# A change to a kernel

A Trainium2 kernel in raw Bass. Each change is traced through the code before it is run; then its result is given, and at the end why.

## The inputs

From the reference program:

~~~python
kernel_name = 'mk_perceiver_d2_seqx_r8_9ee1ab'
~~~

The reference program's inputs, by name, type and shape:

~~~text
x: float32 [4, 128, 128]
ctx_1024: float32 [4, 2048, 128]
mask_BxS2_ik1: int32 [4, 2048]
L0_xattn_Wq: float32 [128, 128]
L0_xattn_Wk: float32 [128, 128]
L0_xattn_Wv: float32 [128, 128]
L0_attn_kernel: float32 [3, 16, 128, 64]
L0_attn_WO: float32 [1, 1024, 128]
L0_ffn_gate_w: float32 [128, 8]
L0_ffn_gate_b: float32 [8]
L0_ffn_w1: float32 [8, 128, 256]
L0_ffn_b1: float32 [8, 256]
L0_ffn_w2: float32 [8, 256, 128]
L0_ffn_b2: float32 [8, 128]
L1_xattn_Wq: float32 [128, 128]
L1_xattn_Wk: float32 [128, 128]
L1_xattn_Wv: float32 [128, 128]
L1_xattn_lambda_q1: float32 [4]
L1_xattn_lambda_q2: float32 [4]
L1_xattn_lambda_k1: float32 [4]
L1_xattn_lambda_k2: float32 [4]
L1_attn_Wq: float32 [128, 128]
L1_attn_bq: float32 [128]
L1_attn_Wk: float32 [128, 128]
L1_attn_bk: float32 [128]
L1_attn_Wv: float32 [128, 128]
L1_attn_bv: float32 [128]
L1_attn_Wo: float32 [128, 128]
L1_attn_bo: float32 [128]
L1_attn_g1: float32 [128]
L1_attn_be1: float32 [128]
L1_attn_W1: float32 [128, 512]
L1_attn_b1: float32 [512]
L1_attn_W2: float32 [512, 128]
L1_attn_b2: float32 [128]
L1_attn_g2: float32 [128]
L1_attn_be2: float32 [128]
L1_ffn_Wg: float32 [32, 128]
L1_ffn_W_gate_up: float32 [32, 128, 64]
L1_ffn_W_down: float32 [32, 32, 128]
L1_ffn_Ws_gate_up: float32 [2, 128, 64]
L1_ffn_Ws_down: float32 [2, 32, 128]
~~~

## The kernel

This version passes the check below. Parts that the changes do not touch are left out, as marked.

~~~python
from contextlib import ExitStack
import concourse.bass as bass
from concourse import mybir
ALU = mybir.AluOpType
ACT = mybir.ActivationFunctionType
AX = mybir.AxisListType
F32 = mybir.dt.float32
BF16 = mybir.dt.bfloat16
I32 = mybir.dt.int32
NAMES = ['x', 'ctx_1024', 'mask_BxS2_ik1', 'L0_xattn_Wq', 'L0_xattn_Wk', 'L0_xattn_Wv', 'L0_attn_kernel',
         'L0_attn_WO', 'L0_ffn_gate_w', 'L0_ffn_gate_b', 'L0_ffn_w1', 'L0_ffn_b1', 'L0_ffn_w2', 'L0_ffn_b2',
         'L1_xattn_Wq', 'L1_xattn_Wk', 'L1_xattn_Wv', 'L1_xattn_lambda_q1', 'L1_xattn_lambda_q2',
# ... lines 13 to 16 left out
def build_program(nc, t, out):
    P = 128
    B, S, D = t['x'].shape
    T = B * S
    KEYS = t['ctx_1024'].shape[1]
    KC = KEYS // P
# ... lines 23 to 27 left out
    with ExitStack() as ctx:
        def sb(name, shape, dt=F32):
            return ctx.enter_context(nc.sbuf_tensor(name, shape, dt))
        def sem(name):
            return ctx.enter_context(nc.semaphore(name))
        ps = ctx.enter_context(nc.psum_tensor("ps", [P, 8, BANK], F32))
# ... lines 34 to 37 left out
        ident = sb("ident", [P, P])
# ... lines 39 to 43 left out
        minus_half = sb("minus_half", [P, 64])
        small_w = sb("small_w", [P, 5, D])
        wqk0, wv0_t, wk1_t, wv1_t, wq1_t = (small_w[:, i, :] for i in range(5))
        wide = sb("wide", [P, 16384])
# ... lines 48 to 77 left out
        E0 = t['L0_ffn_gate_w'].shape[1]
        HC0 = t['L0_ffn_w1'].shape[2] // P
# ... lines 80 to 83 left out
        h0_t = wide[:, 8192:16384].rearrange("p (i c) -> p i c", i=E0 * HC0)
# ... lines 85 to 91 left out
        b1_cols = sb("b1_cols", [P, BR0 + BR1])
# ... lines 93 to 97 left out
        gate_e = sb("gate_e", [P, B, E0])
        gate_sum = sb("gate_sum", [P, B])
        gate_r = sb("gate_r", [P, B])
        gates0 = sb("gates0", [P, B, E0])
        gates0_t = aux_t[0:E0, :]
        HH = 32
        HG = HH // 4
        ITEMS = B * HG
# ... lines 106 to 117 stand in the diff
        probs_d = (wide[:, 0:4096], weights[:, 0:4096])
        k_square = wide[:, 0:4096].bitcast(BF16)
        q_rows = wide[:, 4096:12288].bitcast(BF16)
        acc_sb = wide[:, 12288:13312].rearrange("p (i c) -> p i c", i=2)
        heads_d = wide[:, 13312:14464].rearrange("p (i v) -> p i v", v=VCOLS)
        q_parts = wide[:, 14464:15232].bitcast(BF16).rearrange("p (i c) -> p i c", i=3)
        shift_parts = wide[:, 15232:15424].bitcast(BF16).rearrange("p (i g c) -> p i g c", i=ITEMS, g=3)
        key_ring = work[:, 0:4096].bitcast(BF16).rearrange("p (i c) -> p i c", i=SLOTS)
# ... lines 126 to 132 stand in the diff
        of_j12 = small_d[:, 84:88]
        lam_prod = small_d[:, 104:112].rearrange("p (a f) -> p a f", a=2)
        lam_sum = small_d[:, 112:114]
        lam_exp = small_d[:, 114:116]
        neg_lam = small_d[:, 116:117]
        k_norms = small_d[0:HH, 120:136]
        k_norm = small_d[0:HH, 136:137]
        q_norm = small_d[0:HH, 137:138]
        bound_h = small_d[0:HH, 138:139]
# ... lines 142 to 145 left out
        den_r = small_d[:, 144:272]
# ... lines 147 to 162 left out
        qk_norm = wide[:, 3584:3712]
# ... lines 164 to 167 left out
        res1 = wide[:, 5264:5776].rearrange("p (b n) -> p b n", b=B)
        attn1 = wide[:, 5776:6288].rearrange("p (b n) -> p b n", b=B)
# ... lines 170 to 175 stand in the diff
        EC = E1 * I1 // P
        EPC = P // I1
# ... lines 178 to 227 left out
        x_done = sem("x_done")
# ... lines 229 to 249 left out
        cols_ready = sem("cols_ready")
# ... lines 251 to 254 left out
        gate_step = sem("gate_step")
        g0_trans = sem("g0_trans")
# ... lines 257 to 264 stand in the diff
        ksq_ready = sem("ksq_ready")
        kn_mm = sem("kn_mm")
# ... lines 267 to 275 left out
        bound_step = sem("bound_step")
        bound_trans = sem("bound_trans")
# ... lines 278 to 284 stand in the diff
        shift_mm = sem("shift_mm")
        shift_maxed = sem("shift_maxed")
        shift_step = sem("shift_step")
        shift_trans = sem("shift_trans")
        shift_rows = sem("shift_rows")
        ring_loaded = [sem(f"ring_loaded{i}") for i in range(SLOTS)]
# ... lines 291 to 297 stand in the diff
        comb_step = sem("comb_step")
        x_diff = sem("x_diff")
# ... lines 300 to 309 left out
        lin_step = sem("lin_step")
# ... lines 311 to 317 stand in the diff
        qn_ready = sem("qn_ready")
# ... lines 319 to 338 left out
        def norm_vector(dve, n, eps, src=x, dst=xn):
# ... lines 340 to 349 left out
            for b in range(B):
                nc.vector.tensor_scalar(dst[:, b, :], src[:, b, :], mean_var[:, b, 0:1], rstd[:, b:b + 1],
                                        ALU.subtract, ALU.mult).then_inc(ln_xn, 1)
        def norm_gpsimd(pool, n):
            pool.wait_ge(ln_step, 3 * n + 3)
            nc.gpsimd.tensor_tensor(rstd[:], var_eps[:], minus_half[:, 0:B], ALU.pow).then_inc(ln_rstd, 1)
        def norm_tensor(pe, n, src=xn):
# ... lines 357 to 364 left out
        def _(sp):
            sp.dma_start(x[:], t['x'].rearrange("b s f -> s b f")).then_inc(x_loaded, 16)
            ctx_d = t['ctx_1024'].rearrange("b (c p) f -> b p c f", p=P)
            for b in range(B):
                sp.dma_start(ctx_sb[:, b * KC:(b + 1) * KC, :], ctx_d[b]).then_inc(ctx_loaded[b], 16)
                if b >= 1:
                    sp.wait_ge(s0_masked, b)
                sp.dma_start(mask_sb, t['mask_BxS2_ik1'][b:b + 1, :].broadcast_to([P, KEYS]))\
                  .then_inc(mask_loaded, 16)
            sp.wait_ge(k_third, GROUPS)
            sp.dma_start(w_qkv.rearrange("p c (h d) -> p c h d", h=HEADS),
                         t['L0_attn_kernel'].rearrange("c h m d -> m c h d")).then_inc(attn0_loaded, 16)
            wo_d = t['L0_attn_WO'][0].rearrange("(d i two) m -> two d i m", i=PAIRS, two=2)
            for i in range(2):
                sp.dma_start(w_out0[DH * i:DH * (i + 1), :, :], wo_d[i]).then_inc(attn0_loaded, 16)
            sp.wait_ge(s1_mm, B)
# ... lines 381 to 408 stand in the diff
                sp.dma_start(dst, t['L1_attn_' + name]).then_inc(lin_loaded, 16)
            sp.dma_start(w2_1, t['L1_attn_W2'].rearrange("(k p) c -> p k c", p=P)).then_inc(lin_loaded, 16)
            for dst, name in ((b_qkv1[:, 0:D], 'bq'), (b_qkv1[:, D:2 * D], 'bk'), (b_qkv1[:, 2 * D:3 * D], 'bv'),
                              (b_out1, 'bo'), (b2_1, 'b2')):
                sp.dma_start(dst, t['L1_attn_' + name].rearrange("(a f) -> a f", a=1)).then_inc(lin_loaded, 16)
            for i, name in enumerate(('g1', 'be1', 'g2', 'be2')):
                sp.dma_start(affine[:, i, :], t['L1_attn_' + name].rearrange("(a f) -> a f", a=1).broadcast_to([P, D]))\
                  .then_inc(lin_loaded, 16)
            sp.dma_start(w_gate, t['L1_ffn_Wg']).then_inc(lin_loaded, 16)
            sp.wait_ge(pv_done, (ITEMS + 2) * QUADS)
            for i in range(2):
                half = gate_up[:, i, :].rearrange("p (e n) -> p e n", n=I1)
                cols = slice(I1 * i, I1 * (i + 1))
                sp.dma_start(half[:, 0:E1, :], t['L1_ffn_W_gate_up'][:, :, cols].rearrange("e c n -> c e n"))                  .then_inc(moe1_loaded, 16)
                sp.dma_start(half[:, E1:E1 + NS, :], t['L1_ffn_Ws_gate_up'][:, :, cols].rearrange("e c n -> c e n"))                  .then_inc(moe1_loaded, 16)
            sp.dma_start(down[:, 0:EC, :], t['L1_ffn_W_down'].rearrange("(m e) i c -> (e i) m c", m=EC)).then_inc(moe1_loaded, 16)
            sp.dma_start(down[0:NS * I1, EC, :], t['L1_ffn_Ws_down'].rearrange("e i c -> (e i) c")).then_inc(moe1_loaded, 16)
            sp.wait_ge(x_final, B)
            sp.dma_start(out.rearrange("b s f -> s b f"), x[:]).then_inc(stored, 16)
            sp.wait_ge(stored, 16)
        @block.gpsimd
        def _(pool):
            nc.gpsimd.memset(ident[:], 0.0).then_inc(ident_zero, 1)
            nc.gpsimd.memset(ident_h[:], 0.0).then_inc(ident_zero, 1)
            nc.gpsimd.memset(minus_half[:], -0.5).then_inc(half_ready, 1)
# ... lines 434 to 457 left out
            pool.wait_ge(x_done, 2 * B)
            pool.wait_ge(ln_rstd, 3)
            nc.gpsimd.memset(key_ring[KROWS:ROWS, :, :], 1.0).then_inc(ring_ones, 1)
            pool.wait_ge(ring_ones, 1)
            nc.gpsimd.memset(v_stage, 0.0).then_inc(stage_set, 1)
            pool.wait_ge(stage_set, 1)
            for i in range(2):
                nc.gpsimd.memset(v_stage[:, :, :, VCOLS * i + 8:VCOLS * i + 9], 1.0).then_inc(stage_set, 1)
            norm_gpsimd(pool, 3)
# ... lines 467 to 473 stand in the diff
                    pool.wait_ge(pv_done, b * (HG * QUADS) + (g + 1) * QUADS)
                    nc.gpsimd.tensor_copy(
                        v_stage[:, g % 2, :, 0:2 * VCOLS].rearrange("p c (i v) -> p c i v", i=2)[:, :, :, 0:8],
# ... lines 477 to 486 stand in the diff
        @block.scalar
        def _(act):
            for i, name in enumerate(('L0_xattn_Wq', 'L0_xattn_Wk', 'L0_xattn_Wv', 'L1_xattn_Wk',
# ... lines 490 to 535 left out
            nc.scalar.copy(b1_cols[:], ps[:, 1, 0:BR0 + BR1]).then_inc(cols_ready, 1)
# ... lines 537 to 559 left out
            probs1_out(B - 1)
# ... lines 561 to 582 stand in the diff
            act.wait_ge(q1_mm, 1)
            nc.scalar.copy(q_parts[:, 0, :], ps[:, 0, :]).then_inc(q1_part, 1)
# ... lines 585 to 596 stand in the diff
            nc.scalar.copy(wg_t, ps[:, 7, 0:E1]).then_inc(wg_ready, 1)
            act.wait_ge(lin_step, 1)
            nc.scalar.activation(qk_low, qk_low, ACT.Exp).then_inc(lin_exp, 1)
# ... lines 600 to 605 stand in the diff
            nc.scalar.copy(lin_t, ps[:, 6, :]).then_inc(lc_ready, 1)
            act.wait_ge(a1_trans, 1)
            nc.scalar.copy(attn1_t, ps[:, 5, :]).then_inc(a1_ready, 1)
            for k in range(FC):
                act.wait_ge(f1_mm, k + 1)
                nc.scalar.activation(h1_t[:, k, :], ps[:, k, :], ACT.Gelu, bias=b1_cols[:, BR0 + k:BR0 + k + 1])\
# ... lines 612 to 627 left out
        def _(dve):
# ... lines 629 to 651 left out
            def add_context(b):
                dve.wait_ge(s0_exp, b + 1)
                nc.vector.reciprocal(rsum0[:, b:b + 1], sum0[:, b:b + 1]).then_inc(s0_rsum, 1)
                dve.wait_ge(s0_rsum, b + 1)
                dve.wait_ge(y0_mm, b + 1)
                nc.vector.scalar_tensor_tensor(x[:, b, :], ps[:, 2, 0:D], rsum0[:, b:b + 1], x[:, b, :],
                                               ALU.mult, ALU.add).then_inc(x_done, 1)
            for b in range(B + 1):
# ... lines 660 to 669 left out
                    mask_max(b - 1)
# ... lines 671 to 677 stand in the diff
            nc.vector.tensor_reduce(of_j12, ident[:, 0:12].rearrange("p (a j) -> p j a", j=4), AX.X, ALU.add)\
              .then_inc(consts_d, 1)
            dve.wait_ge(rows_loaded, ROW_LOADS)
            nc.vector.tensor_tensor(lam_prod, lam_load[:, 0:4:2, :], lam_load[:, 1:4:2, :], ALU.mult).then_inc(lam_step, 1)
            dve.wait_ge(lam_step, 1)
            nc.vector.tensor_reduce(lam_sum, lam_prod, AX.X, ALU.add).then_inc(lam_step, 1)
# ... lines 684 to 687 left out
            def max_heads(b):
                dve.wait_ge(s1_mm, b + 1)
                nc.vector.tensor_reduce(max1[:, b, :], ps[:, 0:4, :].rearrange("p k (h c) -> p (k h) c", c=S),
                                        AX.X, ALU.max).then_inc(s1_max, 1)
                dve.wait_ge(s1_max, 2 * b + 1)
                nc.vector.tensor_scalar_mul(nmax1[:, b, :], max1[:, b, :], -SCALE0).then_inc(s1_max, 1)
            def normalise(b):
                dve.wait_ge(s1_exp, b + 1)
                nc.vector.reciprocal(rsum1[:, b, :], sum1[:, b, :]).then_inc(s1_norm, 1)
# ... lines 697 to 713 left out
            for b in range(B):
                dve.wait_ge(y1_mm, b + 1)
                nc.vector.tensor_tensor(x[:, b, :], x[:, b, :], ps[:, b, 0:D], ALU.add).then_inc(x_done, 1)
            dve.wait_ge(x_done, 2 * B)
            norm_vector(dve, 2, 1e-5)
            dve.wait_ge(consts, 3)
# ... lines 720 to 735 stand in the diff
            dve.wait_ge(picks0_step, 3)
# ... lines 737 to 743 stand in the diff
            dve.wait_ge(gate_exp, 1)
            nc.vector.reciprocal(gate_r[:], gate_sum[:]).then_inc(gate_step, 1)
            dve.wait_ge(gate_step, 3)
            nc.vector.tensor_tensor(gate_e[:], gate_e[:], gates0[:], ALU.mult).then_inc(gate_step, 1)
# ... lines 748 to 761 stand in the diff
                    nc.vector.scalar_tensor_tensor(x[:, b, :], ps[:, 4 + e % 2, b * D:(b + 1) * D],
                                                   gates0[:, b, e:e + 1], x[:, b, :], ALU.mult, ALU.add)\
                      .then_inc(x_moe, 1)
                for i in (0, 1):
                    dve.wait_ge(kn_mm, 2 * e + i + 1)
                    nc.vector.tensor_reduce(k_norms[:, 2 * e + i:2 * e + i + 1], ps[0:HH, 6 * i, :], AX.X, ALU.max)\
                      .then_inc(kn_max, 1)
            dve.wait_ge(kn_max, GROUPS)
            nc.vector.reduce_max(k_norm, k_norms, AX.X).then_inc(kn_all, 1)
            dve.wait_ge(lam_expd, 1)
            nc.vector.scalar_tensor_tensor(neg_lam, lam_exp[:, 0:1], -1.0, lam_exp[:, 1:2], ALU.mult, ALU.add)\
              .then_inc(lam_step, 1)
            dve.wait_ge(lam_step, 3)
# ... lines 775 to 780 stand in the diff
            left = xn[:].rearrange("p b f -> p (b f)")
# ... lines 782 to 787 left out
            for j in range(4):
                nc.vector.tensor_scalar(q_masked[:, :, :, j, :], q_parts.rearrange("p i (b c) -> p i b c", b=B),
                                        of_j[:, j:j + 1], None, ALU.mult).then_inc(q_masked_ready, 1)
            dve.wait_ge(qn_mm, 1)
            nc.vector.reduce_max(q_norm, ps[0:HH, 1, :], AX.X).then_inc(bound_step, 1)
            dve.wait_ge(kn_all, 1)
            dve.wait_ge(bound_step, 1)
            nc.vector.tensor_tensor(bound_h, q_norm, k_norm, ALU.mult).then_inc(bound_step, 1)
            dve.wait_ge(bound_trans, 1)
            nc.vector.reduce_max(bound, ps[0:1, 2, 0:HH], AX.X).then_inc(bound_step, 1)
# ... lines 798 to 801 left out
            with dve.If(is_safe < 1):
                with dve.Fori(0, B) as b:
                    for h in range(HH):
                        dve.wait_ge(shift_mm, b * HH + (h + 1 + 4 * SLOTS))
                        nc.vector.tensor_reduce(shift_max[:, bass.ds(b * HH + h, 1)],
                                                ps[:, 4 * (h % 2):4 * (h % 2) + 4, :].rearrange("p k c -> p (k c)"),
                                                AX.X, ALU.max, negate=True).then_inc(shift_maxed, 1)
                dve.wait_ge(shift_maxed, B * HH + 2)
# ... lines 810 to 815 left out
                nc.vector.tensor_copy(shift_parts[:, :, 1, :], l_v).then_inc(shift_step, 1)
# ... lines 817 to 823 stand in the diff
                        q_rows[KROWS:ROWS, n * BANK:(n + 1) * BANK].rearrange("p (j c) -> p j c", j=4),
                        ps[0:12, n % 2, 0:S].unsqueeze(1).to_broadcast([12, 4, S]),
                        of_j12[0:12, :].unsqueeze(2).to_broadcast([12, 4, S]), ALU.mult).then_inc(shift_rows, 1)
# ... lines 827 to 849 stand in the diff
            dve.wait_ge(kv_ready, 1)
# ... lines 851 to 853 left out
            nc.vector.tensor_scalar(qk_low, q_k, 0.0, None, ALU.min).then_inc(lin_step, 1)
            dve.wait_ge(lin_exp, 1)
            nc.vector.tensor_scalar_add(qk_low, qk_low, -1.0).then_inc(lin_step, 1)
            dve.wait_ge(lin_step, 2)
            nc.vector.scalar_tensor_tensor(qk1, q_k, 0.0, qk_low, ALU.max, ALU.add).then_inc(lin_step, 1)
# ... lines 859 to 865 stand in the diff
            dve.wait_ge(kv_ready, 2)
            nc.vector.tensor_tensor(kv_diag.rearrange("p b (h c) -> p b h c", c=DH1),
                                    ps[:, 4, :].rearrange("p (b h c) -> p b h c", b=B, c=DH1),
                                    of_eight.unsqueeze(1).unsqueeze(3).to_broadcast([P, B, HEADS1, DH1]), ALU.mult)\
              .then_inc(kv_ready, 1)
            dve.wait_ge(lo_mm, 1)
            nc.vector.tensor_tensor(res1, xn[:], ps[:, 7, :].rearrange("p (b n) -> p b n", b=B), ALU.add).then_inc(lin_step, 1)
            dve.wait_ge(lin_step, 7)
            norm_vector(dve, 5, 1e-12, res1, attn1)
            def affine_vector(n, i):
                dve.wait_ge(ln_xn, B * (n + 1))
                nc.vector.tensor_tensor(attn1 if i == 0 else res1, attn1 if i == 0 else res1,
                                        affine[:, i, :].unsqueeze(1).to_broadcast([P, B, D]), ALU.mult).then_inc(lin_step, 1)
                dve.wait_ge(lin_step, 8 + i)
                nc.vector.tensor_tensor(attn1 if i == 0 else res1, attn1 if i == 0 else res1,
                                        affine[:, i + 1, :].unsqueeze(1).to_broadcast([P, B, D]), ALU.add).then_inc(lin_step, 1)
            affine_vector(5, 0)
            dve.wait_ge(lin_step, 9)
            dve.wait_ge(f2_mm, 1)
            nc.vector.tensor_tensor(qk_res, attn1, ps[:, 4, :].rearrange("p (b n) -> p b n", b=B), ALU.add).then_inc(f2_res, 1)
# ... lines 886 to 888 left out
            dve.wait_ge(lin_step, 11)
            nc.vector.tensor_tensor(x[:], x[:], res1, ALU.add).then_inc(x_lin, 1)
            dve.wait_ge(x_lin, 1)
            norm_vector(dve, 7, 1e-5)
            nc.vector.tensor_copy(spread.rearrange("p (e i) -> p e i", i=I1),
                                  ident[0:E1, 0:E1].unsqueeze(2).to_broadcast([E1, E1, I1])).then_inc(spread_ready, 1)
# ... lines 895 to 909 left out
            nc.vector.tensor_tensor(gate1, gate1, struck1, ALU.mult).then_inc(g1_step, 1)
            dve.wait_ge(g1_step, 5)
            nc.vector.tensor_reduce(gsum1, gate1, AX.X, ALU.add).then_inc(g1_step, 1)
            dve.wait_ge(g1_step, 6)
            nc.vector.reciprocal(grec1, gsum1).then_inc(g1_step, 1)
            dve.wait_ge(g1_step, 7)
            nc.vector.tensor_tensor(gate1, gate1, grec1.unsqueeze(2).to_broadcast([P, B, E1]), ALU.mult).then_inc(g1_step, 1)
            for m in range(EC + 1):
                rows = P if m < EC else NS * I1
                dve.wait_ge(silu_ready, m + 1)
                dst = hid1_t[0:rows, m * T:(m + 1) * T]
                if m < EC:
                    nc.vector.tensor_tensor(silu[m % 2], silu[m % 2], ps[:, 3 + 3 * (m % 2), :], ALU.mult).then_inc(hid_half, 1)
                    dve.wait_ge(hid_half, m + 1)
                    nc.vector.tensor_tensor(dst, silu[m % 2], ps[:, 4 + 3 * (m % 2), :], ALU.mult).then_inc(hid_step, 1)
                else:
                    nc.vector.scalar_tensor_tensor(dst, silu[m % 2][0:rows, :], 1.0 / NS, ps[0:rows, 3 + 3 * (m % 2), :],
                                                   ALU.mult, ALU.mult).then_inc(hid_step, 1)
            for b in range(B):
                dve.wait_ge(down_mm, b + 1)
                nc.vector.tensor_tensor(x[:, b, :], x[:, b, :], ps[:, b, 0:D], ALU.add).then_inc(x_final, 1)
        @block.tensor
        def _(pe):
# ... lines 933 to 938 left out
            nc.tensor.transpose(ps[:, 1, 0:D], raw_w[:, 5, :], ident[:]).then_inc(small_mm, 1)
# ... lines 940 to 989 left out
            for b in range(B + 1):
                if b < B:
                    for j in range(GB):
                        n = GB * b + j
                        transpose_group(n)
                        if j >= 1:
                            if j == 1 and b >= 2:
                                pe.wait_ge(x_done, b - 1)
# ... lines 998 to 1006 left out
            nc.tensor.transpose(ps[:, 1, 0:BR0 + BR1], b1_rows[:], ident[0:BR0 + BR1, 0:BR0 + BR1]).then_inc(cols_mm, 1)
            norm_tensor(pe, 1)
            pe.wait_ge(attn0_loaded, 48)
            pe.wait_ge(cols_ready, 1)
# ... lines 1011 to 1076 left out
            for b in range(B):
                nc.tensor.matmul(ps[:, 0, b * E0:(b + 1) * E0], xn_t[:, b * S:(b + 1) * S], gate_w[:],
                                 start=True, stop=False)
                mm = nc.tensor.matmul(ps[:, 0, b * E0:(b + 1) * E0], ones_row[:], gate_b[:], start=False, stop=True)
            mm.then_inc(lg0_mm, 1)
# ... lines 1082 to 1094 stand in the diff
                    for k in range(HC0):
                        mm = nc.tensor.matmul(ps[:, 4 + e % 2, b * D:(b + 1) * D], h0_t[:, HC0 * e + k, b * S:(b + 1) * S],
                                              w2_0[:, e, k, :], start=(k == 0), stop=(k == HC0 - 1))
# ... lines 1098 to 1129 left out
            pe.wait_ge(q1_square, 1)
# ... lines 1131 to 1147 stand in the diff
                            for n in range(4):
                                mm = nc.tensor.matmul(ps[:, 4 * (h % 2) + n, :],
                                                      q_rows[0:KROWS, bass.ds(b * (HG * BANK) + (g * BANK + j * S), S)],
                                                      key_ring[0:KROWS, g % SLOTS, n * BANK:(n + 1) * BANK],
                                                      start=True, stop=True)
                            mm.then_inc(shift_mm, 1)
                pe.wait_ge(shift_step, 4)
                for n in range(ITEMS):
                    if n >= 2:
                        pe.wait_ge(shift_rows, n - 1)
# ... lines 1158 to 1221 stand in the diff
            for b in range(B):
                nc.tensor.matmul(ps[:, b, 0:3 * D], xn_t[:, b * S:(b + 1) * S], w_qkv1, start=True, stop=False)
                mm = nc.tensor.matmul(ps[:, b, 0:3 * D], ones_row[:], b_qkv1, start=False, stop=True)
            mm.then_inc(lin_mm, 1)
            pe.wait_ge(lin_step, 6)
            for b in range(B):
                tr = nc.tensor.transpose(ps[:, 5, b * S:(b + 1) * S], qk1[:, b, 0:D], ident[:])
# ... lines 1229 to 1245 left out
            pe.wait_ge(lin_step, 9)
# ... lines 1247 to 1311 left out
~~~

## The check

Each version is built for the chip and then run in the instruction-level simulator with its race detector on. The run must end, and the outputs must be finite and agree with the reference within bounds. A version can fail by a data race, a semaphore race, a deadlock, NaN or inf, wrong values, a read of memory that it has not written, or a refusal by the build. The simulator fills memory that was never written with NaN and refuses most reads of bytes that still belong to an earlier tile.

## Change 1, to the kernel above

~~~diff
--- before.py
+++ after.py
@@ -106,12 +106,19 @@
         PAIRS_QK = ((0, 0), (0, 1), (1, 0), (1, 1), (0, 2), (2, 0))
         KROWS = 16 * len(PAIRS_QK)
         ROWS = KROWS + 12
+        RING_LOADS = 16 * len(PAIRS_QK)
         SCALE1 = 0.5
-        UNITS = ((0, 3), (3, 3), (6, 2), (8, 3), (11, 3), (14, 2))
-        NU = len(UNITS)
+        UNIT = 2
+        NBUF = 3
+        UNITS = []
+        for g in range(HG):
+            UNITS.append([(c, UNIT) for c in range(0, KC, UNIT)])
+            if g % 4 == 3:
+                UNITS[g][-1:] = [(KC - 2, 1), (KC - 1, 1)]
+        UNIT0 = [sum(len(u) for u in UNITS[:g]) for g in range(HG + 1)]
+        NU = UNIT0[HG]
         QUADS = KC // 4
-        QUAD_OF = [(c + n - 1) // 4 for c, n in UNITS]
-        UNIT_OF = [max(k for k, (c, n) in enumerate(UNITS) if c <= 4 * w + 3) for w in range(QUADS)]
+        GI = 4
         SLOTS = 4
         VCOLS = 9
         LIMIT = 64.0
@@ -126,7 +133,6 @@
         q_masked = work[:, 4096:7168].bitcast(BF16).rearrange("p (i b j c) -> p i b j c", i=3, b=B, j=4)
         v_stage = work[:, 7168:8192].rearrange("p (i c v) -> p i c v", i=2, c=KC)
         small_d = small_w.rearrange("p i f -> p (i f)")
-        fold = small_d[:, 0:32]
         of_half = small_d[:, 32:64]
         of_half_h = small_d[:, 64:80].bitcast(BF16)
         of_j = small_d[:, 80:84]
@@ -170,6 +176,7 @@
         attn1_t = wide[:, 6288:6800]
         h1_t = wide[:, 6800:8848].rearrange("p (k c) -> p k c", k=FC)
         qk_rs = wide[:, 8848:8976]
+        qk_root = wide[:, 8976:9104]
         qk_res = qk1.rearrange("p b n -> p (b n)")[:, 0:512].rearrange("p (b n) -> p b n", b=B)
         E1, I1 = t['L1_ffn_W_down'].shape[0:2]
         NS = t['L1_ffn_Ws_down'].shape[0]
@@ -257,8 +264,7 @@
         g0_ready = sem("g0_ready")
         b2_mm = sem("b2_mm")
         h0_mm = sem("h0_mm")
-        h0_even = sem("h0_even")
-        h0_odd = sem("h0_odd")
+        h0_relu = sem("h0_relu")
         e0_mm = sem("e0_mm")
         x_moe = sem("x_moe")
         consts_d = sem("consts_d")
@@ -278,7 +284,7 @@
         safe_ready = sem("safe_ready")
         q_masked_ready = sem("q_masked_ready")
         q_rows_zero = sem("q_rows_zero")
-        q_rows_loaded = sem("q_rows_loaded")
+        q_rows_loaded = [sem(f"q_rows_loaded{i}") for i in range(SLOTS)]
         ring_ones = sem("ring_ones")
         stage_set = sem("stage_set")
         shift_loaded = [sem(f"shift_loaded{i}") for i in range(SLOTS)]
@@ -291,7 +297,7 @@
         scores_mm = sem("scores_mm")
         exp_done = sem("exp_done")
         pv_done = sem("pv_done")
-        acc_copied = sem("acc_copied")
+        acc_added = sem("acc_added")
         staged = sem("staged")
         fold_mm = sem("fold_mm")
         folded = sem("folded")
@@ -311,7 +317,7 @@
         lin_exp = sem("lin_exp")
         lin_v = sem("lin_v")
         lin_sq = sem("lin_sq")
-        lin_pow = sem("lin_pow")
+        lin_root = sem("lin_root")
         kv_mm = sem("kv_mm")
         kv_ready = sem("kv_ready")
         qn_trans = sem("qn_trans")
@@ -381,28 +387,43 @@
             sp.dma_start(w1_0.rearrange("p e k c -> p e (k c)"), t['L0_ffn_w1'].rearrange("e c h -> c e h"))\
               .then_inc(ffn0_loaded, 16)
             sp.dma_start(w2_0, t['L0_ffn_w2'].rearrange("e (k p) c -> p e k c", p=P)).then_inc(ffn0_loaded, 16)
-            sp.wait_ge(q_masked_ready, 4)
-            for g in range(HG):
-                for r, (part, _) in enumerate(PAIRS_QK):
-                    dst = q_rows[16 * r:16 * (r + 1), :].rearrange("p (b g c) -> p b g c", b=B, g=HG)[:, :, g, :]
-                    src = q_masked[16 * g:16 * (g + 1), part, :, :, :].rearrange("p b j c -> p b (j c)")
-                    sp.dma_start(dst, src).then_inc(q_rows_loaded, 16)
             def load_keys(b, g, loaded):
                 for r, (_, part) in enumerate(PAIRS_QK):
                     sp.dma_start(key_ring[16 * r:16 * (r + 1), g % SLOTS, :],
                                  k_parts[16 * g:16 * (g + 1), part, bass.ds(b * KEYS, KEYS)])\
                       .then_inc(loaded[g % SLOTS], 16)
+            sp.wait_ge(x_done, 2 * B)
+            for g in range(SLOTS):
+                load_keys(0, g, ring_loaded)
+            sp.wait_ge(q_masked_ready, 4)
+            for g in range(HG):
+                if g >= SLOTS:
+                    sp.wait_ge(q_rows_loaded[g % SLOTS], RING_LOADS)
+                for r, (part, _) in enumerate(PAIRS_QK):
+                    dst = q_rows[16 * r:16 * (r + 1), :].rearrange("p (b g c) -> p b g c", b=B, g=HG)[:, :, g, :]
+                    src = q_masked[16 * g:16 * (g + 1), part, :, :, :].rearrange("p b j c -> p b (j c)")
+                    sp.dma_start(dst, src).then_inc(q_rows_loaded[g % SLOTS], 16)
             sp.wait_ge(safe_ready, 1)
             is_safe = sp.value_load(safe)
             with sp.If(is_safe < 1):
+                for i in range(SLOTS):
+                    sp.wait_ge(ring_loaded[i], RING_LOADS)
                 with sp.Fori(0, B) as b:
                     for g in range(HG):
                         sp.wait_ge(shift_mm, b * HH + (4 * g + 4))
                         load_keys(b, g, shift_loaded)
-                sp.wait_ge(shift_mm, B * HH + 4 * SLOTS)
-            with sp.Fori(0, B) as b:
+                for g in range(SLOTS):
+                    sp.wait_ge(shift_mm, B * HH + 4 * (g + 1))
+                    load_keys(0, g, shift_loaded)
+            for g in range(SLOTS, HG):
+                sp.wait_ge(scores_mm, UNIT0[g - SLOTS + 1])
+                load_keys(0, g, ring_loaded)
+            with sp.Fori(1, B) as b:
                 for g in range(HG):
-                    sp.wait_ge(scores_mm, b * (HG * NU) + (g + 1) * NU)
+                    if g < SLOTS:
+                        sp.wait_ge(scores_mm, (b - 1) * NU + UNIT0[g - SLOTS + 1 + HG])
+                    else:
+                        sp.wait_ge(scores_mm, b * NU + UNIT0[g - SLOTS + 1])
                     load_keys(b, g, ring_loaded)
             for dst, name in ((w_qkv1[:, 0:D], 'Wq'), (w_qkv1[:, D:2 * D], 'Wk'), (w_qkv1[:, 2 * D:3 * D], 'Wv'),
                               (w_out1, 'Wo'), (w1_1, 'W1')):
@@ -467,7 +488,7 @@
             pool.wait_ge(x_moe, B * (E0 + 1))
             pool.wait_ge(ln_rstd, 4)
             pool.wait_ge(stage_set, 3)
-            nc.gpsimd.memset(q_rows[KROWS:ROWS, :], 0.0).then_inc(q_rows_zero, 1)
+            nc.gpsimd.memset(wide[KROWS:ROWS, 4096:8192], 0.0).then_inc(q_rows_zero, 1)
             pool.wait_ge(q_rows_zero, 1)
             with pool.Fori(0, B) as b:
                 for g in range(HG):
@@ -477,10 +498,6 @@
                         v1[:, bass.ds(b * KC, KC), 16 * g:16 * (g + 1)].rearrange("p c (i v) -> p c i v", i=2))\
                       .then_inc(staged, 1)
             norm_gpsimd(pool, 4)
-            pool.wait_ge(lin_step, 5)
-            for i in range(2):
-                nc.gpsimd.tensor_tensor(qk_rs[:, 64 * i:64 * (i + 1)], qk_norm[:, 64 * i:64 * (i + 1)], minus_half[:],
-                                        ALU.pow).then_inc(lin_pow, 1)
             norm_gpsimd(pool, 5)
             norm_gpsimd(pool, 6)
             norm_gpsimd(pool, 7)
@@ -561,22 +578,23 @@
             act.wait_ge(s1_mm, B)
             nc.scalar.activation(k_square, k_parts[:, 0, :], ACT.Square).then_inc(ksq_ready, 1)
             norm_scalar(act, 2)
-            def relu_even(i):
+            def relu(i):
                 act.wait_ge(h0_mm, i + 1)
                 nc.scalar.activation(h0_t[:, i, :], ps[:, 1 + i % 3, :], ACT.Relu, bias=b1_cols[:, i:i + 1])\
-                  .then_inc(h0_even, 1)
-            relu_even(0)
-            relu_even(2)
+                  .then_inc(h0_relu, 1)
+            for i in range(3):
+                relu(i)
             act.wait_ge(gate_step, 1)
             for b in range(B):
                 ex = nc.scalar.activation(gate_e[:, b, :], logits0[:, b, 0:E0], ACT.Exp, bias=ntop0[:, b:b + 1],
                                           accum_out=gate_sum[:, b:b + 1])
             ex.then_inc(gate_exp, 1)
-            relu_even(4)
+            for i in range(3, 6):
+                relu(i)
             act.wait_ge(g0_trans, 1)
             nc.scalar.copy(gates0_t, ps[0:E0, 7, :]).then_inc(g0_ready, 1)
-            for i in range(6, E0 * HC0, 2):
-                relu_even(i)
+            for i in range(6, E0 * HC0):
+                relu(i)
             act.wait_ge(lam_step, 2)
             nc.scalar.activation(lam_exp, lam_sum, ACT.Exp).then_inc(lam_expd, 1)
             norm_scalar(act, 3)
@@ -585,12 +603,15 @@
             nc.scalar.activation(aux_t[:], ps[:, 0, :], ACT.Square).then_inc(q1_square, 1)
             with act.Fori(0, B) as b:
                 for g in range(HG):
-                    for k, (c, n) in enumerate(UNITS):
-                        act.wait_ge(scores_mm, b * (HG * NU) + (NU * (g + SLOTS) + k + 1))
-                        act.wait_ge(pv_done, b * (HG * QUADS) + (QUADS * (g + 1) + QUAD_OF[k] + 1))
+                    for k, (c, n) in enumerate(UNITS[g]):
+                        u = UNIT0[g] + k
+                        act.wait_ge(scores_mm, b * NU + (u + 1))
+                        if c % 4 == 0:
+                            act.wait_ge(pv_done, b * (HG * QUADS) + (QUADS * (g + 1) + c // 4 + 1))
+                        bank = UNIT * (u % NBUF)
                         half = probs_d[c // 8]
                         nc.scalar.activation(half[:, (c % 8) * BANK:(c % 8 + n) * BANK],
-                                             ps[:, 3 * (k % 2):3 * (k % 2) + n, :].rearrange("p k c -> p (k c)"),
+                                             ps[:, bank:bank + n, :].rearrange("p k c -> p (k c)"),
                                              ACT.Exp, scale=SCALE1).then_inc(exp_done, 1)
             norm_scalar(act, 4)
             act.wait_ge(wg_trans, 1)
@@ -600,6 +621,8 @@
             act.wait_ge(lin_step, 3)
             nc.scalar.copy(v1s, ps[:, 0:4, 2 * D:3 * D]).then_inc(lin_v, 1)
             nc.scalar.activation(qk_sq, qk1, ACT.Square).then_inc(lin_sq, 1)
+            act.wait_ge(lin_step, 5)
+            nc.scalar.activation(qk_root, qk_norm, ACT.Sqrt).then_inc(lin_root, 1)
             act.wait_ge(qn_trans, 1)
             nc.scalar.copy(qn_t, ps[:, 5, :]).then_inc(qn_ready, 1)
             act.wait_ge(lc_mm, 1)
@@ -671,7 +694,6 @@
                 if b >= 1:
                     add_context(b - 1)
             dve.wait_ge(x_done, B)
-            nc.vector.tensor_reduce(fold, ident[:].rearrange("p (a r) -> p r a", r=32), AX.X, ALU.add)
             nc.vector.tensor_reduce(of_half, ident[:].rearrange("p (h c) -> p h c", c=4), AX.X, ALU.add)
             nc.vector.tensor_reduce(of_half_h, ident[:].rearrange("p (h c) -> p h c", c=4), AX.X, ALU.max)
             nc.vector.tensor_reduce(of_j, ident[:].rearrange("p (a j c) -> p j a c", j=4, c=4), AX.XY, ALU.add)
@@ -720,16 +742,10 @@
             dve.wait_ge(lg0_mm, 1)
             nc.vector.tensor_copy(logits0[:, :, 0:E0], ps[:, 0, 0:B * E0].rearrange("p (b e) -> p b e", b=B))\
               .then_inc(picks0_step, 1)
-            def relu_odd(i):
-                dve.wait_ge(h0_mm, i + 1)
-                nc.vector.tensor_scalar(h0_t[:, i, :], ps[:, 1 + i % 3, :], b1_cols[:, i:i + 1], 0.0,
-                                        ALU.add, ALU.max).then_inc(h0_odd, 1)
             dve.wait_ge(picks0_step, 1)
             for b in range(B):
                 mx = nc.vector.max(top0[:, b, :], logits0[:, b, 0:E0])
             mx.then_inc(picks0_step, 1)
-            dve.wait_ge(cols_ready, 1)
-            relu_odd(1)
             dve.wait_ge(picks0_step, 2)
             nc.vector.tensor_scalar_mul(ntop0[:], top0[:, :, 0], -1.0).then_inc(gate_step, 1)
             nc.vector.tensor_copy(picks0[:, :, 0:2], top0[:, :, 0:2]).then_inc(picks0_step, 1)
@@ -737,7 +753,6 @@
             for b in range(B):
                 mr = nc.vector.match_replace(struck0[:, b, :], picks0[:, b, :], logits0[:, b, :], NEVER)
             mr.then_inc(picks0_step, 1)
-            relu_odd(3)
             dve.wait_ge(picks0_step, 4)
             nc.vector.tensor_tensor(gates0[:], struck0[:, :, 0:E0], logits0[:, :, 0:E0], ALU.not_equal)\
               .then_inc(gate_step, 1)
@@ -748,14 +763,11 @@
             dve.wait_ge(gate_step, 4)
             nc.vector.tensor_tensor(gates0[:], gate_e[:], gate_r[:].unsqueeze(2).to_broadcast([P, B, E0]), ALU.mult)\
               .then_inc(gate_step, 1)
-            relu_odd(5)
             dve.wait_ge(gate_step, 5)
             dve.wait_ge(b2_mm, 1)
             for b in range(B):
                 nc.vector.tensor_tensor(x[:, b, :], x[:, b, :], ps[:, 7, b * D:(b + 1) * D], ALU.add).then_inc(x_moe, 1)
             for e in range(E0):
-                if 2 * e + 7 < E0 * HC0:
-                    relu_odd(2 * e + 7)
                 dve.wait_ge(e0_mm, e + 1)
                 for b in range(B):
                     dve.wait_ge(x_moe, B * e + b + 1)
@@ -775,6 +787,7 @@
             nc.vector.tensor_scalar_add(neg_lam, neg_lam, -0.8).then_inc(lam_step, 1)
             dve.wait_ge(x_moe, B * (E0 + 1))
             norm_vector(dve, 3, 1e-5)
+            nc.vector.memset(wide[KROWS:ROWS, 8192:12288], 0.0).then_inc(q_rows_zero, 1)
             dve.wait_ge(q1_part, 1)
             dve.wait_ge(q1_square, 1)
             dve.wait_ge(ln_trans, 4)
@@ -817,7 +830,7 @@
                 dve.wait_ge(shift_step, 3)
                 nc.vector.tensor_tensor(shift_parts[:, :, 2, :], l_v, shift_parts[:, :, 1, :], ALU.subtract)\
                   .then_inc(shift_step, 1)
-                dve.wait_ge(q_rows_zero, 1)
+                dve.wait_ge(q_rows_zero, 2)
                 for n in range(ITEMS):
                     dve.wait_ge(shift_trans, n + 1)
                     nc.vector.tensor_tensor(
@@ -827,23 +840,34 @@
             with dve.Fori(0, B) as b:
                 for g in range(HG):
                     dve.wait_ge(pv_done, b * (HG * QUADS) + QUADS * (g + 3))
-                    nc.vector.tensor_copy(acc_sb[:, g % 2, :], ps[:, 6, :]).then_inc(acc_copied, 1)
-                    dve.wait_ge(fold_mm, b * HG + (g + 1))
-                    nc.vector.tensor_copy(heads_d[:, bass.ds(b * HH + 4 * g, 4), :],
-                                          ps[:, 7, 0:4 * VCOLS].rearrange("p (j v) -> p j v", j=4)).then_inc(folded, 1)
-            dve.wait_ge(folded, ITEMS + 1)
-            num = heads_d[:, :, 0:8]
-            nc.vector.reciprocal(den_r, heads_d[:, :, 8]).then_inc(comb_step, 1)
-            dve.wait_ge(comb_step, 1)
-            nc.vector.tensor_tensor(num, num, den_r.unsqueeze(2).to_broadcast([P, B * HH, 8]), ALU.mult)\
-              .then_inc(comb_step, 1)
-            dve.wait_ge(comb_step, 2)
-            by_head = x[:].rearrange("p b (h v) -> p (b h) v", v=8)
-            nc.vector.scalar_tensor_tensor(by_head, heads_d[:, 1:B * HH:2, 0:8], neg_lam, by_head, ALU.mult, ALU.add)\
-              .then_inc(comb_step, 1)
-            dve.wait_ge(comb_step, 3)
-            nc.vector.tensor_tensor(by_head, heads_d[:, 0:B * HH:2, 0:8], by_head, ALU.add).then_inc(x_diff, 1)
-            dve.wait_ge(x_diff, 1)
+                    acc = acc_sb[32 * (g % GI):32 * (g % GI + 1), g // GI, :]
+                    for n in range(4):
+                        tile_n = ps[32 * n:32 * (n + 1), 6 + g % 2, :]
+                        if n == 0:
+                            nc.vector.tensor_copy(acc, tile_n).then_inc(acc_added, 1)
+                        else:
+                            dve.wait_ge(acc_added, b * (HG * 4) + (4 * (g + 2) + n))
+                            nc.vector.tensor_tensor(acc, acc, tile_n, ALU.add).then_inc(acc_added, 1)
+                    if g % GI == GI - 1:
+                        dve.wait_ge(fold_mm, b * (HG // GI) + (g // GI + 1))
+                        nc.vector.tensor_copy(heads_d[:, bass.ds(b * HH + 4 * GI * (g // GI), 4 * GI), :],
+                                              ps[:, 7, 0:4 * GI * VCOLS].rearrange("p (h v) -> p h v", v=VCOLS))\
+                          .then_inc(folded, 1)
+                dve.wait_ge(folded, b * (HG // GI) + (HG // GI + 1))
+                heads_b = heads_d[:, bass.ds(b * HH, HH), :]
+                den_b = den_r[:, bass.ds(b * HH, HH)]
+                nc.vector.reciprocal(den_b, heads_b[:, :, 8]).then_inc(comb_step, 1)
+                dve.wait_ge(comb_step, b * 3 + 1)
+                nc.vector.tensor_tensor(heads_b[:, :, 0:8], heads_b[:, :, 0:8],
+                                        den_b.unsqueeze(2).to_broadcast([P, HH, 8]), ALU.mult).then_inc(comb_step, 1)
+                dve.wait_ge(comb_step, b * 3 + 2)
+                x_b = x[:, bass.ds(b, 1), :].rearrange("p a (h v) -> p (a h) v", v=8)
+                by_half = heads_b[:, :, 0:8].rearrange("p (h i) v -> p h i v", i=2)
+                nc.vector.scalar_tensor_tensor(x_b, by_half[:, :, 1, :], neg_lam, x_b, ALU.mult, ALU.add)\
+                  .then_inc(comb_step, 1)
+                dve.wait_ge(comb_step, b * 3 + 3)
+                nc.vector.tensor_tensor(x_b, by_half[:, :, 0, :], x_b, ALU.add).then_inc(x_diff, 1)
+            dve.wait_ge(x_diff, B)
             norm_vector(dve, 4, 1e-5)
             nc.vector.tensor_reduce(of_eight, ident[:].rearrange("p (h c) -> p h c", c=DH1), AX.X, ALU.add)\
               .then_inc(kv_ready, 1)
@@ -859,7 +883,15 @@
             dve.wait_ge(lin_sq, 1)
             by_head = "p b (h c) -> p (b h) c"
             nc.vector.tensor_reduce(qk_norm, qk_sq.rearrange(by_head, c=DH1), AX.X, ALU.add).then_inc(lin_step, 2)
-            dve.wait_ge(lin_pow, 2)
+            dve.wait_ge(lin_root, 1)
+            nc.vector.reciprocal(qk_rs, qk_root).then_inc(lin_root, 1)
+            dve.wait_ge(lin_root, 2)
+            nc.vector.scalar_tensor_tensor(qk_root, qk_rs, -0.5, qk_rs, ALU.mult, ALU.mult).then_inc(lin_root, 1)
+            dve.wait_ge(lin_root, 3)
+            nc.vector.tensor_tensor(qk_root, qk_root, qk_norm, ALU.mult).then_inc(lin_root, 1)
+            dve.wait_ge(lin_root, 4)
+            nc.vector.scalar_tensor_tensor(qk_rs, qk_root, 1.5, qk_rs, ALU.add, ALU.mult).then_inc(lin_root, 1)
+            dve.wait_ge(lin_root, 5)
             nc.vector.tensor_tensor(qk1.rearrange(by_head, c=DH1), qk1.rearrange(by_head, c=DH1),
                                     qk_rs.unsqueeze(2).to_broadcast([P, 2 * B * HEADS1, DH1]), ALU.mult).then_inc(lin_step, 1)
             dve.wait_ge(kv_mm, 1)
@@ -1082,13 +1114,11 @@
             pe.wait_ge(ffn0_loaded, 32)
             def hidden(i):
                 if i >= 3:
-                    last = i - 3
-                    pe.wait_ge(h0_even if last % 2 == 0 else h0_odd, last // 2 + 1)
+                    pe.wait_ge(h0_relu, i - 2)
                 nc.tensor.matmul(ps[:, 1 + i % 3, :], w1_0[:, i // HC0, i % HC0, :], xn_t[:], start=True, stop=True)\
                   .then_inc(h0_mm, 1)
             def expert(e):
-                pe.wait_ge(h0_even, e + 1)
-                pe.wait_ge(h0_odd, e + 1)
+                pe.wait_ge(h0_relu, HC0 * (e + 1))
                 if e >= 2:
                     pe.wait_ge(x_moe, B * e)
                 for b in range(B):
@@ -1131,17 +1161,18 @@
             nc.tensor.matmul(ps[0:HH, 1, :], of_half, aux_t[:], start=True, stop=True).then_inc(qn_mm, 1)
             pe.wait_ge(bound_step, 2)
             nc.tensor.transpose(ps[0:1, 2, 0:HH], bound_h, ident[0:HH, 0:HH]).then_inc(bound_trans, 1)
-            pe.wait_ge(q_rows_zero, 1)
-            pe.wait_ge(q_rows_loaded, 16 * HG * len(PAIRS_QK))
+            pe.wait_ge(q_rows_zero, 2)
             pe.wait_ge(ring_ones, 1)
             pe.wait_ge(safe_ready, 1)
             is_safe = pe.value_load(safe)
             with pe.If(is_safe < 1):
                 pe.sem_inc(shift_maxed, 2)
                 pe.sem_inc(shift_mm, 4 * SLOTS)
+                for i in range(SLOTS):
+                    pe.wait_ge(q_rows_loaded[i], HG // SLOTS * RING_LOADS)
                 with pe.Fori(0, B) as b:
                     for g in range(HG):
-                        pe.wait_ge(shift_loaded[g % SLOTS], (b * (HG // SLOTS) + (g // SLOTS + 1)) * (16 * len(PAIRS_QK)))
+                        pe.wait_ge(shift_loaded[g % SLOTS], (b * (HG // SLOTS) + (g // SLOTS + 1)) * RING_LOADS)
                         for j in range(4):
                             h = 4 * g + j
                             pe.wait_ge(shift_maxed, b * HH + (h + 1))
@@ -1158,64 +1189,71 @@
                     nc.tensor.matmul(ps[0:12, n % 2, 0:S], shift_parts[:, n, :, :].rearrange("p g c -> p (g c)"),
                                      ident_h[:], start=True, stop=True).then_inc(shift_trans, 1)
                 pe.wait_ge(shift_rows, ITEMS)
-            pe.sem_inc(scores_mm, NU * SLOTS)
-            pe.sem_inc(exp_done, 2)
+                for i in range(SLOTS):
+                    pe.wait_ge(shift_loaded[i], (B * (HG // SLOTS) + 1) * RING_LOADS)
+            pe.sem_inc(exp_done, NBUF)
             pe.sem_inc(pv_done, 2 * QUADS)
-            pe.sem_inc(acc_copied, 1)
+            pe.sem_inc(acc_added, 2 * 4)
             pe.sem_inc(folded, 1)
-            def score_unit(b, g, k):
-                if k == 0:
-                    pe.wait_ge(ring_loaded[g % SLOTS], (b * (HG // SLOTS) + (g // SLOTS + 1)) * (16 * len(PAIRS_QK)))
-                pe.wait_ge(exp_done, b * (HG * NU) + (NU * g + k + 1))
-                c, n = UNITS[k]
+            def score_unit(b, u):
+                g = max(i for i in range(HG) if UNIT0[i] <= u)
+                c, n = UNITS[g][u - UNIT0[g]]
+                if c == 0:
+                    pe.wait_ge(q_rows_loaded[g % SLOTS], (g // SLOTS + 1) * RING_LOADS)
+                    pe.wait_ge(ring_loaded[g % SLOTS], (b * (HG // SLOTS) + (g // SLOTS + 1)) * RING_LOADS)
+                pe.wait_ge(exp_done, b * NU + (u + 1))
                 for i in range(n):
-                    mm = nc.tensor.matmul(ps[:, 3 * (k % 2) + i, :], key_ring[0:ROWS, g % SLOTS, (c + i) * P:(c + i + 1) * P],
+                    mm = nc.tensor.matmul(ps[:, UNIT * (u % NBUF) + i, :],
+                                          key_ring[0:ROWS, g % SLOTS, (c + i) * P:(c + i + 1) * P],
                                           q_rows[0:ROWS, bass.ds(b * (HG * BANK) + g * BANK, BANK)],
                                           start=True, stop=True)
                 mm.then_inc(scores_mm, 1)
-            def weigh_quad(b, g, w):
+            def weigh_quad(b, g, w, u):
                 if w == 0:
-                    pe.wait_ge(acc_copied, b * HG + (g + 1))
+                    pe.wait_ge(acc_added, b * (HG * 4) + 4 * (g + 1))
+                    if g % GI == 1:
+                        pe.wait_ge(folded, b * (HG // GI) + (g // GI + 1))
                     pe.wait_ge(staged, b * HG + (g + 1))
-                pe.wait_ge(exp_done, b * (HG * NU) + (NU * g + UNIT_OF[w] + 3))
+                pe.wait_ge(exp_done, b * NU + (u + 1 + NBUF))
                 for n in range(4):
                     c = 4 * w + n
-                    mm = nc.tensor.matmul(ps[32 * n:32 * (n + 1), 6, :], v_stage[:, g % 2, c, :],
+                    mm = nc.tensor.matmul(ps[32 * n:32 * (n + 1), 6 + g % 2, :], v_stage[:, g % 2, c, :],
                                           probs_d[c // 8][:, (c % 8) * BANK:(c % 8 + 1) * BANK],
                                           start=(w == 0), stop=(w == QUADS - 1))
                 mm.then_inc(pv_done, 1)
-            def fold_item(b, g):
-                pe.wait_ge(acc_copied, b * HG + (g + 2))
-                pe.wait_ge(folded, b * HG + (g + 1))
+            def fold_items(b, q):
+                pe.wait_ge(acc_added, b * (HG * 4) + 4 * (GI * (q + 1) + 2))
                 for j in range(4):
-                    mm = nc.tensor.matmul(ps[:, 7, VCOLS * j:VCOLS * (j + 1)], acc_sb[:, g % 2, j * S:(j + 1) * S],
-                                          fold[:, VCOLS * (j // 2):VCOLS * (j // 2 + 1)], start=True, stop=True)
+                    mm = nc.tensor.matmul(
+                        ps[:, 7, 0:4 * GI * VCOLS].rearrange("p (i j v) -> p i j v", i=GI, j=4)[:, :, j, :],
+                        acc_sb[:, q, j * S:(j + 1) * S],
+                        ident[:].rearrange("p (i r) -> p i r", i=GI)[:, :, VCOLS * (j // 2):VCOLS * (j // 2 + 1)],
+                        start=True, stop=True)
                 mm.then_inc(fold_mm, 1)
-            def items(b, last):
-                for g in range(HG):
-                    more = g + 1 < HG
-                    score_unit(b, g, 2)
-                    if g >= 1:
-                        fold_item(b, g - 1)
-                    score_unit(b, g, 3)
-                    weigh_quad(b, g, 0)
-                    score_unit(b, g, 4)
-                    weigh_quad(b, g, 1)
-                    score_unit(b, g, 5)
-                    for k in (0, 1):
-                        if more:
-                            score_unit(b, g + 1, k)
-                        elif not last:
-                            score_unit(b + 1, 0, k)
-                        weigh_quad(b, g, 2 + k)
-                fold_item(b, HG - 1)
-            score_unit(0, 0, 0)
-            score_unit(0, 0, 1)
+            def item(b, g, last, fold=None):
+                for k, (c, n) in enumerate(UNITS[g]):
+                    u = UNIT0[g] + k
+                    if u + NBUF < NU:
+                        score_unit(b, u + NBUF)
+                    elif not last:
+                        score_unit(b + 1, u + NBUF - NU)
+                    if (c + n) % 4 == 0:
+                        weigh_quad(b, g, c // 4, u)
+                    if fold and c == 10:
+                        fold_items(*fold)
+            def later_items(b, last):
+                for g in range(1, HG):
+                    item(b, g, last, (b, g // GI - 1) if g % GI == 0 else None)
+            for u in range(NBUF):
+                score_unit(0, u)
+            item(0, 0, False)
             with pe.Fori(0, B - 1) as b:
-                items(b, False)
-            items(B - 1, True)
+                later_items(b, False)
+                item(b + 1, 0, False, (b, 1))
+            later_items(B - 1, True)
+            fold_items(B - 1, 1)
             pe.wait_ge(lin_loaded, 16 * 16)
-            pe.wait_ge(folded, ITEMS + 1)
+            pe.wait_ge(folded, ITEMS // GI + 1)
             norm_tensor(pe, 4)
             nc.tensor.transpose(ps[:, 7, 0:E1], w_gate, ident[0:E1, 0:E1]).then_inc(wg_trans, 1)
             pe.wait_ge(ln_done, 5)
~~~

### Trace

1. Hunks in diff order.
   - Constants: `UNITS` becomes one list per group, with `UNIT`, `NBUF`, `UNIT0`, `NU`, `GI`, `RING_LOADS`.
   - `fold` dropped; `qk_root` added at `wide[:, 8976:9104]`.
   - Semaphores: `h0_relu`, `q_rows_loaded[4]`, `acc_added`, `lin_root`.
   - SP: early key loads, per-slot query-row loads, new ring waits.
   - Pool: memset narrowed to `wide[KROWS:ROWS, 4096:8192]`; the pow block removed.
   - ACT: all relus, unit loop on banks 0-5, a Sqrt.
   - DVE: relus removed, second memset of `wide[KROWS:ROWS, 8192:12288]`, quadrant adds, per-batch combine, Newton step.
   - PE: relu waits, scores over three buffers, accumulators in banks 6/7, fold in bank 7.

2. Unit arithmetic. The dropped `UNITS` covered 16 chunks, so `KC` is 16 and `QUADS` 4. HG = 8. Six groups have 8 units; g = 3 and 7 have 9, ending (14,1),(15,1). `UNIT0` = 0,8,16,24,33,41,49,57,66, so NU = 66. 66 is divisible by 3, so `u % NBUF` restarts correctly at each batch.

3. Scores against exp. Is a bank overwritten before its exp? `exp_done` is preset to 3; unit u waits `b * NU + (u + 1)`, that is the exp of u-3. For u=3 the value 4 needs exp 0; for u=65 it needs exp 62; unit 0 of b=1 waits 67, needing exp 63 of b=0. `weigh_quad` waits `u + 1 + NBUF`, the exp of u itself. ACT waits `pv_done` only at `c % 4 == 0`, which covers each quad, the split last one included. Closed.

4. Key ring. Load g=4 waits `UNIT0[1]` = 8, the end of group 0 in that slot. For b=1, g=0 it waits `UNIT0[5]` = 41, the end of group 4. For g=7 it waits `UNIT0[4]` = 33, the end of group 3. PE's `ring_loaded` counts are 96 per load. Each new load follows PE's wait on the earlier one in that slot. `q_rows_loaded[i]` gets its second 96 only after SP waited for the first. Closed. The earlier owners of `work` are on lines left out.

5. Accumulator banks. `acc_added` is preset to 8. PE at g waits 32b + 4(g+1): g=2 waits 12, which is group 0's four adds. DVE's wait before add n is 8 + 4g + n, exactly the earlier adds. At b=1, g=0 PE waits 36 = 8 + 28, group 6 done in bank 6. Closed.

6. Does the fold clear an open accumulation in bank 7? By the Trainium skill's PSUM page, `first_mm` clears the whole bank on the quadrants written. Fold (b,0) is issued in group 4, which uses bank 6, after `acc_added` 24, when group 3 is read. Group 5 then waits `folded` 2. Fold (b,1) is issued in the next batch's group 0; group 1 waits `folded` 2b+1. No group is open in bank 7. The columns of the four j matmuls are disjoint. Closed.

7. Fold layout. `acc` puts group g at partitions 32(g%4). The identity view selects partition 32i + 9(j//2) + v for column (i, j, v), giving head 4i+j, and the copy goes to `16*(g//GI)`. DVE at group 3 waits `fold_mm` 1, which PE issues in item 4; PE needs only group 3's adds for it. No cycle. The adds take one PSUM input and one SBUF input, so the two-SBUF-inputs quadrant rule does not apply.

8. Combine. `folded` wait 2b+3 equals 1 + 2(b+1); `comb_step` moves three per batch; `x_diff` reaches B. Closed.

9. Relus. `hidden(i)` waits `i - 2`, the relu of i-3. `expert(e)` waits `HC0*(e+1)`. ACT does relus 3-5 before `g0_trans`, so PE's needs up to hidden 8 are met. Closed as far as printed.

10. Newton step. Sqrt raises `lin_root` to 1 after `lin_step` 5; DVE waits 1, then 2, 3, 4, 5, one increment each, and the chain is serial. The result is rs(1.5 - 0.5·norm·rs²). Closed; some other owners of the bytes at 8976 lie on omitted lines.

11. `q_rows_zero`. It now has two incrementers. Pool: `nc.gpsimd.memset(wide[KROWS:ROWS, 4096:8192], 0.0).then_inc(q_rows_zero, 1)`. DVE: `nc.vector.memset(wide[KROWS:ROWS, 8192:12288], 0.0).then_inc(q_rows_zero, 1)`. PE and DVE wait for 2, which needs both. But Pool still has `pool.wait_ge(q_rows_zero, 1)`. Can DVE's increment satisfy it?

12. Order of the two increments. Pool's memset follows `x_moe` at B(E0+1), `ln_rstd` 4 and `stage_set` 3. DVE's memset stands after `norm_vector(dve, 3, 1e-5)`, itself fed by the Pool's `ln_rstd` increment. Both therefore become ready after the same rstd event. Nothing printed makes DVE wait on Pool's memset: its waits on `q_rows_zero` come later, in the shift branch. Nothing makes Pool wait on DVE's memset before its own. So the first increment can come from either engine, and the wait for 1 can be met by DVE while Pool's memset is still running.

13. Does Pool's program order settle it? The wait on 1 stands after Pool's memset, but issue is not completion: the Trainium skill's GPSIMD page says consecutive Pool instructions are no barrier between Q7 cores, and tells to put a wait on the producer's completion semaphore between them. That wait no longer identifies its producer. The bytes are disjoint and the staging copies touch `v_stage`, so wrong values need not follow, yet the wait is ambiguous.

14. Other shared semaphores. `shift_maxed`, `acc_added`, `folded`, `exp_done` and `pv_done` get PE presets before any work that leads to the other engine's increments, so those are ordered. Only `q_rows_zero` has unordered sources with an intermediate wait.

15. Ranking. Banks, units, ring and fold close. The one fault is Pool's wait for 1 on a semaphore raised by two unordered memsets, present on every run that reaches it. Forecast: the race detector reports a semaphore race there.

Verdict before the run: it fails with a semaphore race (chance of passing: 13 in 100).

### Result

The version failed with a semaphore race.

~~~text
SemaphoreRace: Pool (I-804) waits for semaphore $190 q_rows_zero >= 1, which can be met by DVE (I-2039) (incremented it to 1) and also by Pool (I-801) (incremented it to 2): on hardware the wait may pass after either.
~~~

## Trying a fix

Steps 11 and 12 found it: Pool's wait for `q_rows_zero >= 1` (I-804) can be met by DVE's added memset (I-2039) or Pool's own (I-801). Waiting for 2 counts both increments, matching the PE and DVE waits, so their order no longer matters.

~~~diff
--- before.py
+++ after.py
@@ -490,5 +490,5 @@
             pool.wait_ge(stage_set, 3)
             nc.gpsimd.memset(wide[KROWS:ROWS, 4096:8192], 0.0).then_inc(q_rows_zero, 1)
-            pool.wait_ge(q_rows_zero, 1)
+            pool.wait_ge(q_rows_zero, 2)
             with pool.Fori(0, B) as b:
                 for g in range(HG):
~~~

A count of 2 is reached only when both memsets have finished, so no single increment is ambiguous. DVE's memset follows norm 3, whose `ln_rstd` increment Pool has already waited for, so no cycle appears in the printed lines. What remains is a hidden second fault: the early key loads into `work` and the bytes of `qk_root` depend on left-out owners. Chance of passing: 77 in 100.

The patched version passed the check.

The pass confirms that a count of 2 closes Pool's wait; the patched version was not run on a chip. The patch adds no order that matters to Pool's staging copies into `v_stage`: they already wait for `pv_done`, which PE first raises after its own wait for 2. A semaphore of its own for DVE's memset would also have left the wait for 1 unambiguous. The forecast's worry over left-out owners did not show.

## Why change 1 failed

The rule behind the message: an increment that could meet a wait in place of one that it counts must be ordered after that wait, or after the increments that it counted. Before the change a single Pool memset zeroed `q_rows[KROWS:ROWS, :]` and was the one printed source of the count, so a wait for 1 named its producer.

On a chip the wait may pass early, but the Pool instructions behind it are copies into `v_stage` and then the norms' pow into `rstd`, disjoint from `wide`, and the copies wait for `pv_done`, which PE first raises after its wait for 2, while PE's and DVE's waits for 2 needed both memsets. By the printed code only the checker objects; that was not run on a chip.

The trace in hindsight. The forecast was right, by the right cause. Steps 11 and 12 decided it. The result settles step 12's open order for this run: DVE incremented first.

Step 4 is false in "Each new load follows PE's wait on the earlier one in that slot": when `is_safe` is below 1, the first four loads of the shift loop, `load_keys(b, g, shift_loaded)` at b = 0 and g below 4, follow only SP's own `ring_loaded` wait and PE's preset of `shift_mm`, with no PE wait on the earlier load. The ring counts recounted hold, and the patched version passed with them unchanged; whether that run took the shift branch is not printed.

Step 6 miscounts in "group 1 waits `folded` 2b+1": with the `b` of fold `(b, 1)`, the next batch's group 1 waits for 2b+3. The last batch's second fold has no next batch and comes after all items, in `fold_items(B - 1, 1)`. Bank 7 still has no open group at either point.

Step 14 speaks of another engine's increments of `pv_done`, but in the printed code PE alone raises it.

Steps 4, 9 and 10 rested partly on left-out lines and say so.

To carry over. When a block of work that raises one semaphore is split over two engines, recheck each wait below the new total: it is unambiguous if the increments that it does not count are ordered after it, or after those that it counts. Otherwise give each engine its own count, or wait for the total where the added order is acceptable.
